# A change to a kernel

A Trainium2 kernel in raw Bass. Each change is traced through the code before it is run; then its result is given, and at the end why.

## The inputs

From the reference program:

~~~python
kernel_name = 'mk_early_fusion_d1_tok_img1024_r4_bf4429'
~~~

The reference program's inputs, by name, type and shape:

~~~text
x: float32 [64, 3, 96, 96]
txt: float32 [64, 32, 256]
L0_tok_W: float32 [768, 256]
L0_tok_b: float32 [256]
L0_tok_class_token: float32 [1, 1, 256]
L0_tok_pos_emb: float32 [1, 37, 256]
L0_attn_W_Q: float32 [256, 256]
L0_attn_W_K: float32 [256, 256]
L0_attn_W_V: float32 [256, 256]
L0_attn_W_O: float32 [256, 256]
L0_ffn_w_gate: float32 [8, 256]
L0_ffn_w_in: float32 [8, 1024, 256]
L0_ffn_w_out: float32 [8, 256, 1024]
~~~

## The kernel

This version passes the check below. Parts that the changes do not touch are left out, as marked.

~~~python
from contextlib import ExitStack
import concourse.bass as bass
from concourse import mybir
ALU = mybir.AluOpType
ACT = mybir.ActivationFunctionType
AX_X = mybir.AxisListType.X
F32 = mybir.dt.float32
F32R = mybir.dt.float32r
BF16 = mybir.dt.bfloat16
U32 = mybir.dt.uint32
P = 128
B, CIN, IMG, PATCH = 64, 3, 96, 16
NPATCH = (IMG // PATCH) ** 2
TXT = 32
S = 1 + NPATCH + TXT
D, H, E, HID = 256, 16, 8, 1024
HD = D // H
DC = D // P
KP = CIN * PATCH * PATCH // P
JC = HID // P
EPS = 1e-5
TILES = (S + 1) // 2
PATCH_TILES = NPATCH // 2
XSLOT = 6
SP1 = S + 1
HC = H // DC
QUAD = 4
GS = 4
GT = GS * S
GROUPS = B // GS
STEPS = GS * DC
VW = 2 * HD + 2
NBIAS = S + 6
def after(engine, semaphore, value):
    if isinstance(value, int) and value <= 0:
        return
    engine.wait_ge(semaphore, value)
def fusion_block(nc, x_t, base, posb, sel, w_patch, w_qkv, w_o, w_g, w_in, w_out, ident_d, bias_l_d, bias_r_d,
                 head_mask_d, iota_d, out):
    ctx = ExitStack()
    with ctx:
        def sb(name, shape, dt=F32):
            return ctx.enter_context(nc.sbuf_tensor(name, shape, dt))
        def sem(name):
            return ctx.enter_context(nc.semaphore(name))
        hid = sb("hid", [P, TILES, D])
        feat = sb("feat", [P, DC, B, S])
        feat_flat = feat[:].rearrange("p c b t -> p c (b t)")
        feat_tb = feat[:].rearrange("p c b t -> p c t b")
# ... lines 50 to 65 left out
        gtmp = sb("gtmp", [P, 8, E])
        gidx = sb("gidx", [P, E], U32)
        psum = ctx.enter_context(nc.psum_tensor("psum", [P, 8, 512], F32))
# ... lines 69 to 87 left out
        ot_ready, me_ready, me_hi_done, me_done = sem("ot_ready"), sem("me_ready"), sem("me_hi_done"), sem("me_done")
        ot_done = sem("ot_done")
        kbd_ready = sem("kbd_ready")
        s_ready, max_done, shifted_ready = sem("s_ready"), sem("max_done"), sem("shifted_ready")
        probs_ready, pt_ready, pt_hi_done, pt_lo_done = (sem("probs_ready"), sem("pt_ready"), sem("pt_hi_done"),
                                                         sem("pt_lo_done"))
        pv_ready, otmp_ready, o_read, on_ready = sem("pv_ready"), sem("otmp_ready"), sem("o_read"), sem("on_ready")
        of_hi, of_lo = sem("of_hi"), sem("of_lo")
        wo_ready, mid_ready = sem("wo_ready"), sem("mid_ready")
        n2_ready, x2t_ready, x2_hi, x2_lo = sem("n2_ready"), sem("x2t_ready"), sem("x2_hi_done"), sem("x2_lo_done")
        g_ready, g_read, gd_ready, ge_ready, gates_ready = (sem("g_ready"), sem("g_read"), sem("gd_ready"),
                                                            sem("ge_ready"), sem("gates_ready"))
        moe_ready, moe_read = sem("moe_ready"), sem("moe_read")
        out_done = sem("out_done")
        early = ExitStack()
        xs = early.enter_context(nc.sbuf_tensor("xs", [P, XSLOT, KP, P], F32))
        wp = early.enter_context(nc.sbuf_tensor("wp", [P, KP, D], F32))
        posb_s = early.enter_context(nc.sbuf_tensor("posb_s", [3, TILES, D], F32))
        sel_s = early.enter_context(nc.sbuf_tensor("sel_s", [3, 2, P], F32))
        raw_qkv = early.enter_context(nc.sbuf_tensor("raw_qkv", [P, DC, 3 * D], F32))
        raw_o = early.enter_context(nc.sbuf_tensor("raw_o", [P, DC, D], F32))
        raw_g = early.enter_context(nc.sbuf_tensor("raw_g", [P, DC, E], F32))
        early.close()
        late = ExitStack()
        def lsb(name, shape, dt=F32):
            return late.enter_context(nc.sbuf_tensor(name, shape, dt))
        of_h, of_l = lsb("of_h", [P, 2, DC, P], F32R), lsb("of_l", [P, 2, DC, P], F32R)
        x2_h, x2_l = lsb("x2_h", [P, 2, DC, P], F32R), lsb("x2_l", [P, 2, DC, P], F32R)
        acc = lsb("acc", [P, 2, D])
        late.close()
        mid = ExitStack()
        def msb(name, shape, dt=F32):
            return mid.enter_context(nc.sbuf_tensor(name, shape, dt))
# ... lines 121 to 126 left out
        rowmax = msb("rowmax", [S, 2, HC])
        probs = msb("probs", [S, 2, HC * SP1])
# ... lines 129 to 135 left out
        PAIRS = TILES // 2
        PATCH_PAIRS = PATCH_TILES // 2
        LAST = TILES - 1
        def token_columns(view, pair, j):
            if isinstance(pair, int):
                tile = 2 * pair + j
                if tile == PATCH_TILES:
                    return view[:, :, 0:NPATCH + 2:NPATCH + 1, :]
                if tile == LAST:
                    return view[:, :, S - 1:S, :]
                first = 2 * tile + (1 if tile < PATCH_TILES else 0)
                return view[:, :, first:first + 2, :]
            raise ValueError(pair)
        def looped_columns(view, pair, j, patch):
            return view[:, :, bass.ds(pair * 4 + 2 * j + (1 if patch else 0), 2), :]
        def pairs(engine, step):
            step(0, lambda v, j: token_columns(v, 1, j))
            with engine.Fori(1, PATCH_PAIRS - 1) as n:
                step(n, lambda v, j: looped_columns(v, n + 1, j, True))
            step(PATCH_PAIRS - 1, lambda v, j: token_columns(v, PATCH_PAIRS, j))
            with engine.Fori(PATCH_PAIRS, PAIRS - 1) as n:
                step(n, lambda v, j: looped_columns(v, n + 1, j, False))
            step(PAIRS - 1, lambda v, j: token_columns(v, PAIRS, j))
        E_BANK, T_BANK = 0, XSLOT // 2
        ROUNDS = PATCH_TILES // XSLOT
        PB = XSLOT // 2
        def embed_bank(slot):
            return psum[:, E_BANK + slot, :].rearrange("p (j d) -> p j d", j=2)
        def turned_bank(slot):
            return psum[:, T_BANK + slot, :].rearrange("p (c j r) -> p c j r", c=DC, j=2)
        PT_BANK, O_BANK, M_BANK = 4, 6, 7
        M = psum[:, M_BANK, :]
        def last_bank_free(pe, g, kind, step, last_group=False):
# ... lines 169 to 188 left out
        def projected(pe, g, step):
            semaphore = (q_ready, k_ready, vt_ready, v_ready)[step // 2]
            pe.wait_ge(semaphore, g * 2 + (step % 2 + 1))
        def group_pairs(engine, group):
            with engine.Fori(0, (GROUPS - 2) // 2) as r:
                group(r * 2 + 1, 1, r)
                group(r * 2 + 2, 0, r + 1)
        def group_columns(g):
            if isinstance(g, int):
                return feat_flat[:, :, g * GT:(g + 1) * GT]
            return feat_flat[:, :, bass.ds(g * GT, GT)]
        def sample_columns(sample):
            if isinstance(sample, int):
                return feat_flat[:, :, sample * S:(sample + 1) * S]
            return feat_flat[:, :, bass.ds(sample * S, S)]
        def me_slice(t, e, half):
            if isinstance(e, int):
                return t[:, half, e, :]
            return t[:, half, bass.ds(e, 1), :].rearrange("p o d -> p (o d)")
        def pt_banks():
            return psum[0:S, PT_BANK:PT_BANK + 2, 0:QUAD * SP1].rearrange("p b (h q) -> p b h q", q=SP1)[:, :, :, 0:S]
        def o_bank():
            return psum[0:S, O_BANK, 0:HC * VW].rearrange("p (h v) -> p h v", v=VW)
        @block.sync
        def _(sp):
            sp.dma_start(wp[:], w_patch).then_inc(w_in_sem, 16)
            sp.dma_start(posb_s[:], posb).then_inc(w_in_sem, 16)
            sp.dma_start(sel_s[:], sel).then_inc(w_in_sem, 16)
            for n in range(XSLOT // 2):
                sp.dma_start(xs[:, 2 * n:2 * n + 2], x_t[2 * n:2 * n + 2].rearrange("i p c t -> p i c t")
                             ).then_inc(x_in[n], 16)
            sp.dma_start(ident[:], ident_d).then_inc(c_in, 16)
            sp.dma_start(head_mask[:], head_mask_d).then_inc(c_in, 16)
            sp.dma_start(iota[:], iota_d).then_inc(c_in, 16)
            sp.dma_start(bias_l[:], bias_l_d).then_inc(c_in, 16)
            sp.dma_start(bias_r[:], bias_r_d).then_inc(c_in, 16)
            with sp.Fori(1, PATCH_TILES // XSLOT) as r:
                for n in range(XSLOT // 2):
                    sp.wait_ge(emb_ready, r * PB + (n + 1 - PB))
                    sp.dma_start(xs[:, 2 * n:2 * n + 2],
                                 x_t[bass.ds(r * XSLOT + 2 * n, 2)].rearrange("i p c t -> p i c t")
                                 ).then_inc(x_in[n], 16)
            sp.dma_start(hid[:, PATCH_TILES:LAST, :], base[0:(LAST - PATCH_TILES) * P].rearrange(
                "(i p) d -> p i d", p=P)).then_inc(base_in, 16)
            sp.dma_start(hid[0:B, LAST, :], base[(LAST - PATCH_TILES) * P:]).then_inc(base_in, 16)
            sp.dma_start(raw_qkv[:], w_qkv).then_inc(wq_in, 16)
            sp.dma_start(raw_o[:], w_o).then_inc(wq_in, 16)
            sp.dma_start(raw_g[:], w_g).then_inc(wq_in, 16)
            sp.dma_start(win_s[:], w_in[0]).then_inc(exp_in, 16)
            sp.dma_start(wout_s[:], w_out[0]).then_inc(exp_in, 16)
            with sp.Fori(1, E) as e:
                sp.wait_ge(me_ready, e * 2)
                sp.dma_start(win_s[:], w_in[bass.ds(e, 1)].rearrange("e p j d -> p (e j) d")).then_inc(exp_in, 16)
                sp.dma_start(wout_s[:], w_out[bass.ds(e, 1)].rearrange("e p j d -> p (e j) d")).then_inc(exp_in, 16)
            def store(n, token_of):
                for j in range(2):
                    sp.wait_ge(moe_read, n * (2 * E) + E * (j + 1))
                    for u in range(2):
                        src = hid[B * u:B * u + B, bass.ds(n * 2 + j, 1), :].rearrange("b o d -> b (o d)")
                        sp.dma_start(out[:, token_of(j, u), :].rearrange("b o d -> b (o d)"), src
                                     ).then_inc(out_done, 16)
            with sp.Fori(0, PATCH_PAIRS) as n:
                store(n, lambda j, u: bass.ds(n * 4 + (2 * j + u + 1), 1))
            store(PATCH_PAIRS, lambda j, u: [slice(0, 1), slice(NPATCH + 1, NPATCH + 2)][u] if j == 0
                  else slice(2 * PATCH_TILES + 2 + u, 2 * PATCH_TILES + 3 + u))
            with sp.Fori(PATCH_PAIRS + 1, PAIRS) as n:
                store(n, lambda j, u: bass.ds(n * 4 + (2 * j + u), 1))
            sp.wait_ge(moe_read, E * TILES)
            sp.dma_start(out[:, S - 1, :], hid[0:B, LAST, :]).then_inc(out_done, 16)
            sp.wait_ge(out_done, 16 * S)
        @block.tensor
        def _(pe):
            mm = nc.tensor.matmul
            def mm3(dst, l_hi, l_lo, r_hi, r_lo, start, stop):
                mm(dst, l_hi, r_hi, start=start, stop=False)
                mm(dst, l_lo, r_hi, start=False, stop=False)
                return mm(dst, l_hi, r_lo, start=False, stop=stop)
            def position(tile):
                if isinstance(tile, int):
                    return posb_s[:, tile, :]
                return posb_s[:, bass.ds(tile, 1), :].rearrange("p o d -> p (o d)")
# ... lines 270 to 320 left out
            def misc(g, step):
                if step < 3 * DC:
                    project(g, step)
                else:
                    turn_v(g, step - 3 * DC)
            def scores(par, step, s):
                c, sample = step % DC, step // DC
                pe.wait_ge(kbd_ready, s + 1)
                after(pe, shifted_ready, s - 1)
                for quad in range(HC // QUAD):
                    dst = psum[0:S, 2 * c + quad, 0:QUAD * SP1]
                    lhs = slice(sample * S, (sample + 1) * S)
                    hs = slice(quad * QUAD, (quad + 1) * QUAD)
                    b0 = (c * HC + quad * QUAD) * SP1
                    mm(dst, bias_l[:], bias_r[:, b0:b0 + QUAD * SP1], start=True, stop=False)
                    last = mm3(dst, qt_hi[:, par, c, lhs], qt_lo[:, par, c, lhs],
                               kbd_hi[:, c, hs, :].rearrange("p h k -> p (h k)"),
                               kbd_lo[:, c, hs, :].rearrange("p h k -> p (h k)"), False, True)
                last.then_inc(s_ready, 1)
            def turn_probs(step, s):
                c = step % DC
                pe.wait_ge(probs_ready, s + 1)
                after(pe, pt_lo_done, s)
                for h in range(HC):
# ... lines 345 to 369 left out
            def group(g, par, e, last_group=False):
                for step in range(STEPS):
                    s = g * STEPS + step
                    nxt = (step + 1) % STEPS
                    if not (last_group and step == STEPS - 1):
                        if nxt == 0:
                            pe.wait_ge(q_ready, g * DC + 2 * DC)
                        scores(par if nxt else 1 - par, nxt, s + 1)
                    turn_probs(step, s)
                    if step % 2 and not (isinstance(g, int) and g == 0 and step == 1):
                        last_bank_free(pe, g, "out", step, last_group)
                        turn_out(g * GS + (step // 2 - 1))
                    if not (isinstance(g, int) and g == 0 and step == 0):
                        weigh(par if step else 1 - par, (step - 1) % STEPS, s - 1)
                    if step == 2:
                        last_bank_free(pe, g, "expert", step, last_group)
                        expert(e, par)
                    if not last_group:
                        last_bank_free(pe, g, "proj", step)
                        misc(g + 1, step)
                    if step == 0:
                        pe.wait_ge(v_ready, g * 2 + 2)
# ... lines 392 to 427 left out
                               wg_hi[:, c, :], wg_lo[:, c, :], c == 0, c == DC - 1)
                last.then_inc(g_ready, 1)
            def experts(i, j, e2, rows=P):
                after(pe, moe_read, i * E + (2 * e2 + 2 - E))
                for c in range(DC):
                    last = mm3(psum[0:rows, e2, :], x2_h[:, j, c, 0:rows], x2_l[:, j, c, 0:rows],
                               me_hi[:, c, 2 * e2:2 * e2 + 2, :].rearrange("p e d -> p (e d)"),
                               me_lo[:, c, 2 * e2:2 * e2 + 2, :].rearrange("p e d -> p (e d)"),
                               c == 0, c == DC - 1)
                last.then_inc(moe_ready, 1)
            def tile3(i, j, rows=P, next_rows=P):
                if next_rows:
                    out_projection(i + 1, 1 - j, next_rows)
                experts(i, j, 0, rows)
                experts(i, j, 1, rows)
                if next_rows:
                    turn_mid(i + 1, 1 - j, next_rows)
                experts(i, j, 2, rows)
                if next_rows:
                    gate(i + 1, 1 - j, next_rows)
                experts(i, j, 3, rows)
            def pair3(n, columns):
                last_pair = isinstance(n, int) and n == PAIRS - 1
                tile3(n * 2, 0)
                tile3(n * 2 + 1, 1, next_rows=B if last_pair else P)
# ... lines 453 to 458 left out
        def _(act):
            nc.scalar.preload_act_table_set("natural_log_exp_and_others")
            def copy(dst, src, scale=1.0):
                return nc.scalar.activation(dst, src, ACT.Copy, scale=scale)
            def guess(n, j=0, width=2, rows=P):
                act.wait_ge(var_ready, n + 1)
                v, lg, g = (root[0:rows, k, j:j + width] for k in range(3))
                nc.scalar.activation(lg, v, ACT.Ln).then_inc(log_ready, 1)
                act.wait_ge(log_ready, n + 1)
                nc.scalar.activation(g, lg, ACT.Exp, scale=-0.5).then_inc(guess_ready, 1)
            def embedded(n, slot):
                act.wait_ge(emb_ready, n + 1)
                copy(hid[:, bass.ds(n * 2, 2), :], embed_bank(slot)).then_inc(emb_read, 1)
            def turned(n, slot, dst):
                act.wait_ge(normed_used, n + 1)
                copy(dst, turned_bank(slot).rearrange("p c j (t b) -> p c (j t) b", b=B)).then_inc(feat_ready, 1)
            def patch_columns(n):
                return feat_tb[:, :, bass.ds(n * 4 + 1, 4), :]
# ... lines 477 to 502 left out
            def split(g):
                after(act, proj_ready, g * STEPS + (3 * DC - STEPS))
                copy(xg_hi[:], group_columns(g)).then_inc(xs_hi, 1)
            def misc(g, par, step):
                if step < 2 * DC:
                    act.wait_ge(proj_ready, g * STEPS + (step + 1))
                    if step < DC:
                        copy(qt_hi[:, par, step, :], M[:, 0:GT], HD ** -0.5).then_inc(proj_hi, 1)
                    else:
                        copy(kt_hi[:, par, step - DC, :, 0:S], M[:, 0:GT].rearrange("p (s t) -> p s t", s=GS)).then_inc(proj_hi, 1)
                elif step < 3 * DC:
                    act.wait_ge(proj_ready, g * STEPS + (step + 1))
                    copy(vt[:, step - 2 * DC, :], M[:, 0:GT]).then_inc(vt_ready, 1)
                else:
                    act.wait_ge(proj_ready, g * STEPS + (step + 1))
                    half = step - 3 * DC
                    copy(v2[:, par, 2 * half:2 * half + 2, :, 0:HD],
                         M[0:S, :].rearrange("p (s h d) -> p s h d", s=2, h=H)).then_inc(proj_hi, 1)
            def exponentials(step, s):
                c = step % DC
                act.wait_ge(shifted_ready, s + 1)
                nc.scalar.activation(probs[:, c, :], probs[:, c, :], ACT.Exp).then_inc(probs_ready, 1)
            def probs_hi(step, s):
                c = step % DC
                act.wait_ge(pt_ready, s + 1)
                after(act, pv_ready, s - 1)
                copy(pt_hi[:, c, :, 0:S].rearrange("p (b h) q -> p b h q", b=2), pt_banks()).then_inc(pt_hi_done, 1)
            def out_low(s):
                act.wait_ge(pv_ready, s + 1)
                after(act, o_read, s)
                copy(otmp[:], o_bank()[:, :, HD:2 * HD]).then_inc(otmp_ready, 1)
            def out_turned(sample):
                act.wait_ge(ot_ready, sample + 1)
                copy(sample_columns(sample), M[:, 0:DC * S].rearrange("p (c t) -> p c t", c=DC)
                     ).then_inc(ot_done, 1)
            def expert(g, e, par):
                act.wait_ge(me_ready, g + 1)
                copy(me_slice(me_hi, e, par), M[:, 0:D]).then_inc(me_hi_done, 1)
            def group(g, par, e, last_group=False):
                for step in range(STEPS):
                    s = g * STEPS + step
                    if step == 0 and not last_group:
                        split(g + 1)
                    probs_hi(step, s)
                    if not (last_group and step == STEPS - 1):
                        exponentials((step + 1) % STEPS, s + 1)
                    if step % 2 and not (isinstance(g, int) and g == 0 and step == 1):
                        out_turned(g * GS + (step // 2 - 1))
                    if not (isinstance(g, int) and g == 0 and step == 0):
                        out_low(s - 1)
                    if step == 2:
                        expert(g, e, par)
                    if not last_group:
                        misc(g + 1, 1 - par, step)
            act.wait_ge(feat_ready, PAIRS + 1)
            act.wait_ge(w_lo_ready, 3)
            act.wait_ge(pads_ready, 3)
# ... lines 560 to 567 left out
            out_turned(B - 1)
            def spread(i, j, src):
                after(act, wo_ready, i - 1)
                copy(of_h[:, j].rearrange("p c (t b) -> p c t b", b=B)[:, :, 0:src.shape[2], :], src
                     ).then_inc(of_hi, 1)
            def mid_hi(i, j, rows=P):
                act.wait_ge(x2t_ready, i + 1)
                after(act, moe_ready, i * 4 - 4)
                copy(x2_h[:, j, :, 0:rows], psum[:, 5, 0:D].rearrange("p (c r) -> p c r", c=DC)[:, :, 0:rows]
                     ).then_inc(x2_hi, 1)
            def gate_exp(i, rows=P):
                act.wait_ge(gd_ready, i + 1)
                nc.scalar.activation(gtmp[0:rows, 2, 1:2], gtmp[0:rows, 2, 0:1], ACT.Exp).then_inc(ge_ready, 1)
            def prepare(i, j, rows=P):
                guess(i + (PAIRS + 1), j, 1, rows)
                mid_hi(i, j, rows)
                gate_exp(i, rows)
            def pair3(n, columns):
                last_pair = isinstance(n, int) and n == PAIRS - 1
                spread(n * 2 + 2, 0, columns(feat_tb, 0))
                prepare(n * 2 + 1, 1)
                if not last_pair:
                    spread(n * 2 + 3, 1, columns(feat_tb, 1))
                prepare(n * 2 + 2, 0, B if last_pair else P)
            act.wait_ge(me_done, GROUPS)
            act.wait_ge(ot_done, B)
            for j in range(2):
                spread(j, j, token_columns(feat_tb, 0, j))
            prepare(0, 0)
            pairs(act, pair3)
        @block.gpsimd
        def _(pool):
            pool.wait_ge(feat_ready, PAIRS + 1)
            pool.wait_ge(w_lo_ready, 3)
            nc.gpsimd.memset(kt_hi[:, :, :, :, S:SP1].bitcast(F32), 0.0).then_inc(pads_ready, 1)
            nc.gpsimd.memset(kt_lo[:, :, :, :, S:SP1].bitcast(F32), 0.0).then_inc(pads_ready, 1)
            nc.gpsimd.memset(v2[:, :, :, :, 2 * HD:VW].bitcast(F32), 1.0).then_inc(pads_ready, 1)
            pool.wait_ge(pads_ready, 3)
            pool.wait_ge(c_in, 80)
            def spread_keys(g, par, step, s):
                c, sample = step % DC, step // DC
                if sample == 0:
                    pool.wait_ge(k_ready, g * DC + DC)
                after(pool, s_ready, s - 1)
                mask = head_mask[:].rearrange("p (h o) -> p h o", o=1).to_broadcast([P, HC, SP1])
                for dst, src in ((kbd_hi, kt_hi), (kbd_lo, kt_lo)):
                    k = src[:, par, c, sample, :].rearrange("p (o k) -> p o k", o=1).to_broadcast([P, HC, SP1])
                    last = nc.gpsimd.tensor_tensor(out=dst[:, c], in0=k, in1=mask, op=ALU.mult)
                last.then_inc(kbd_ready, 1)
            def group(g, par, e, last_group=False):
                for step in range(STEPS):
                    later = (step + 2) % STEPS
                    s = g * STEPS + step + 2
                    if step + 2 < STEPS:
                        spread_keys(g, par, later, s)
                    elif not last_group:
                        spread_keys(g + 1, 1 - par, later, s)
            spread_keys(0, 0, 0, 0)
            spread_keys(0, 0, 1, 1)
            group(0, 0, 0)
            group_pairs(pool, group)
            group(GROUPS - 1, 1, E - 1, last_group=True)
        @block.vector
        def _(dve):
            tt = nc.vector.tensor_tensor
            def hid_tile(n, j, rows=P):
                if isinstance(n, int):
                    return hid[0:rows, 2 * n + j, :]
                return hid[0:rows, bass.ds(n * 2 + j, 1), :].rearrange("p o d -> p (o d)")
            def moments(stats_ready, count, total, tiles):
                for j, r, source in tiles:
                    last = nc.vector.bn_stats(stats[0:r, j, :], source)
                last.then_inc(stats_ready, 1)
                dve.wait_ge(c_in, 80)
                dve.wait_ge(stats_ready, count)
                for j, r, source in tiles:
                    last = nc.vector.bn_aggr(mv[0:r, j, :], stats[0:r, j, :])
                last.then_inc(aggr_ready, 1)
                dve.wait_ge(aggr_ready, total + 1)
                j0, r = tiles[0][0], tiles[0][1]
                nc.vector.tensor_scalar_add(root[0:r, 0, j0:j0 + len(tiles)], mv[0:r, j0:j0 + len(tiles), 1], EPS
                                            ).then_inc(var_ready, 1)
# ... lines 650 to 672 left out
            def class_rows():
                dve.wait_ge(emb_ready, PATCH_PAIRS + 1)
                tt(out=hid_tile(PATCH_PAIRS, 0, B), in0=embed_bank(0)[0:B, 0, :], in1=hid_tile(PATCH_PAIRS, 0, B),
                   op=ALU.add).then_inc(emb_read, 1)
            def split_weights():
                dve.wait_ge(w_hi_ready, 3)
                for lo, raw, hi in ((wqkv_lo, raw_qkv, wqkv_hi), (wo_lo, raw_o, wo_hi), (wg_lo, raw_g, wg_hi)):
                    tt(out=lo[:], in0=raw[:], in1=hi[:], op=ALU.subtract).then_inc(w_lo_ready, 1)
# ... lines 681 to 690 left out
            def split(g):
                dve.wait_ge(xs_hi, g + 1)
                tt(out=xg_lo[:], in0=group_columns(g), in1=xg_hi[:], op=ALU.subtract).then_inc(xs_lo, 1)
            def misc(g, par, step):
                if step < DC:
                    dve.wait_ge(proj_hi, g * 6 + (step + 1))
                    nc.vector.scalar_tensor_tensor(out=qt_lo[:, par, step, :], in0=M[:, 0:GT], scalar=HD ** -0.5,
                                                   in1=qt_hi[:, par, step, :], op0=ALU.mult, op1=ALU.subtract
                                                   ).then_inc(q_ready, 1)
                    return "q"
                if step < 2 * DC:
                    dve.wait_ge(proj_hi, g * 6 + (step + 1))
                    tt(out=kt_lo[:, par, step - DC, :, 0:S], in0=M[:, 0:GT].rearrange("p (s t) -> p s t", s=GS),
                       in1=kt_hi[:, par, step - DC, :, 0:S], op=ALU.subtract).then_inc(k_ready, 1)
                elif step >= 3 * DC:
                    half = step - 3 * DC
                    dve.wait_ge(proj_hi, g * 6 + (2 * DC + half + 1))
                    tt(out=v2[:, par, 2 * half:2 * half + 2, :, HD:2 * HD],
                       in0=M[0:S, :].rearrange("p (s h d) -> p s h d", s=2, h=H),
                       in1=v2[:, par, 2 * half:2 * half + 2, :, 0:HD], op=ALU.subtract).then_inc(v_ready, 1)
            def shift(step, s):
                c = step % DC
                dve.wait_ge(s_ready, s + 1)
                sc = psum[0:S, 2 * c:2 * c + 2, 0:QUAD * SP1].rearrange("p b (h k) -> p b h k", k=SP1)
                mx = rowmax[:, c, :].rearrange("p (b h) -> p b h", b=2)
                nc.vector.tensor_reduce(out=mx, in_=sc[:, :, :, 0:S], op=ALU.max, axis=AX_X).then_inc(max_done, 1)
                dve.wait_ge(max_done, s + 1)
                after(dve, pt_ready, s - 1)
                tt(out=probs[:, c, :].rearrange("p (b h k) -> p b h k", b=2, k=SP1), in0=sc,
                   in1=mx.rearrange("p b (h o) -> p b h o", o=1).to_broadcast([S, 2, QUAD, SP1]),
                   op=ALU.subtract).then_inc(shifted_ready, 1)
            def probs_lo(step, s):
                c = step % DC
                dve.wait_ge(pt_hi_done, s + 1)
                tt(out=pt_lo[:, c, :, 0:S].rearrange("p (b h) q -> p b h q", b=2), in0=pt_banks(),
                   in1=pt_hi[:, c, :, 0:S].rearrange("p (b h) q -> p b h q", b=2), op=ALU.subtract
                   ).then_inc(pt_lo_done, 1)
            def normalise(step, s, sample_turned):
                c = step % DC
                dve.wait_ge(otmp_ready, s + 1)
                after(dve, on_ready, s)
                nc.vector.reciprocal(rden[:, c, :], o_bank()[:, :, 2 * HD])
                tt(out=osum[:], in0=o_bank()[:, :, 0:HD], in1=otmp[:], op=ALU.add).then_inc(o_read, 1)
                dve.wait_ge(o_read, s + 1)
                if sample_turned is not None:
                    after(dve, ot_ready, sample_turned)
                tt(out=o_nat[:, c * P:(c + 1) * P].rearrange("p (h d) -> p h d", h=HC), in0=osum[:],
                   in1=rden[:, c, :].rearrange("p (h o) -> p h o", o=1).to_broadcast([S, HC, HD]), op=ALU.mult
                   ).then_inc(on_ready, 1)
# ... lines 740 to 743 left out
            def group(g, par, e, last_group=False):
                for step in range(STEPS):
                    s = g * STEPS + step
                    if step == 0 and not last_group:
                        split(g + 1)
                    if not (last_group and step == STEPS - 1):
                        shift((step + 1) % STEPS, s + 1)
                    probs_lo(step, s)
                    if not (isinstance(g, int) and g == 0 and step == 0):
                        normalise((step - 1) % STEPS, s - 1, g * GS + (step - 1) // 2)
                    if step == 2:
                        expert(g, e, par)
                    if not last_group:
                        misc(g + 1, 1 - par, step)
            split(0)
            for step in range(STEPS):
                misc(0, 0, step)
            shift(0, 0)
            group(0, 0, 0)
            group_pairs(dve, group)
            group(GROUPS - 1, 1, E - 1, last_group=True)
            normalise(STEPS - 1, GROUPS * STEPS - 1, B - 1)
            def spread(i, j, src):
                dve.wait_ge(of_hi, i + 1)
                r = src.shape[2]
                tt(out=of_l[:, j].rearrange("p c (t b) -> p c t b", b=B)[:, :, 0:r, :], in0=src,
                   in1=of_h[:, j].rearrange("p c (t b) -> p c t b", b=B)[:, :, 0:r, :], op=ALU.subtract
                   ).then_inc(of_lo, 1)
            base_chain = 3 * (PAIRS + 1)
            def middle(i, j, tile, rows=P):
                dve.wait_ge(wo_ready, i + 1)
                after(dve, moe_read, i * E - E)
                tt(out=acc[0:rows, j, :], in0=psum[0:rows, 4, 0:D], in1=tile, op=ALU.add).then_inc(mid_ready, 1)
                dve.wait_ge(mid_ready, i + 1)
                moments(stats3, i + 1, i + (PAIRS + 1), [(j, rows, acc[0:rows, j, :])])
            def norm2(i, j, rows=P):
                normalised(i * CH + base_chain, i + (PAIRS + 1), [(j, rows, acc[0:rows, j, :])], lambda: None,
                           n2_ready)
            CH = 9
            def mid_lo(i, j, rows=P):
                dve.wait_ge(x2_hi, i + 1)
                view = psum[:, 5, 0:D].rearrange("p (c r) -> p c r", c=DC)[:, :, 0:rows]
                tt(out=x2_l[:, j, :, 0:rows], in0=view, in1=x2_h[:, j, :, 0:rows], op=ALU.subtract
                   ).then_inc(x2_lo, 1)
            def gates(i, j, rows=P):
                r = slice(0, rows)
                chain = i * CH + base_chain
                n = [3]
                def link(ins):
                    n[0] += 1
                    ins.then_inc(dve_chain, 1)
                    dve.wait_ge(dve_chain, chain + n[0])
                dve.wait_ge(g_ready, i + 1)
                nc.vector.tensor_copy(gtmp[r, 0, :], psum[r, 6, 0:E]).then_inc(g_read, 1)
                dve.wait_ge(c_in, 80)
                dve.wait_ge(g_read, i + 1)
                link(nc.vector.max(gtmp[r, 1, :], gtmp[r, 0, :]))
                tt(out=gtmp[r, 2, 0:1], in0=gtmp[r, 1, 1:2], in1=gtmp[r, 1, 0:1], op=ALU.subtract
                   ).then_inc(gd_ready, 1)
                link(nc.vector.max_index(gidx[r, :], gtmp[r, 1, :], gtmp[r, 0, :]))
                nc.vector.tensor_copy(gtmp[r, 3, 0:2], gidx[r, 0:2])
                dve.wait_ge(ge_ready, i + 1)
                link(nc.vector.tensor_scalar_add(gtmp[r, 4, 0:1], gtmp[r, 2, 1:2], 1.0))
                link(nc.vector.reciprocal(gtmp[r, 4, 1:2], gtmp[r, 4, 0:1]))
                tt(out=gtmp[r, 4, 2:3], in0=gtmp[r, 2, 1:2], in1=gtmp[r, 4, 1:2], op=ALU.mult)
                link(nc.vector.tensor_scalar(gtmp[r, 5, :], iota[r, :], gtmp[r, 3, 0:1], gtmp[r, 4, 1:2],
                                             ALU.is_equal, ALU.mult))
                link(nc.vector.tensor_scalar(gtmp[r, 0, :], iota[r, :], gtmp[r, 3, 1:2], gtmp[r, 4, 2:3],
                                             ALU.is_equal, ALU.mult))
                tt(out=gtmp[r, 6 + j, :], in0=gtmp[r, 5, :], in1=gtmp[r, 0, :], op=ALU.add).then_inc(gates_ready, 1)
            def combine(i, j, tile, experts, rows=P):
                for e in experts:
                    if e % 2 == 0:
                        dve.wait_ge(moe_ready, i * 4 + (e // 2 + 1))
                    if e == 0:
                        dve.wait_ge(gates_ready, i + 1)
                    else:
                        dve.wait_ge(moe_read, i * E + e)
                    nc.vector.scalar_tensor_tensor(out=acc[0:rows, j, :] if e < E - 1 else tile,
                                                   in0=psum[0:rows, e // 2, (e % 2) * D:(e % 2 + 1) * D],
                                                   scalar=gtmp[0:rows, 6 + j, e:e + 1], in1=acc[0:rows, j, :],
                                                   op0=ALU.mult, op1=ALU.add).then_inc(moe_read, 1)
            def tile3(n, j, rows=P, next_rows=P, ahead=None):
                i = n * 2 + j
                tile = hid_tile(n, j, rows)
                if ahead is not None:
                    spread(i + 2, j, ahead)
                if next_rows:
                    middle(i + 1, 1 - j, hid_tile(n + j, 1 - j, next_rows), next_rows)
                combine(i, j, tile, (0, 1), rows)
                if next_rows:
                    norm2(i + 1, 1 - j, next_rows)
                combine(i, j, tile, (2, 3), rows)
                if next_rows:
                    mid_lo(i + 1, 1 - j, next_rows)
                combine(i, j, tile, (4, 5), rows)
                if next_rows:
                    gates(i + 1, 1 - j, next_rows)
                combine(i, j, tile, (6, 7), rows)
            def pair3(n, columns):
                last_pair = isinstance(n, int) and n == PAIRS - 1
                tile3(n, 0, ahead=columns(feat_tb, 0))
                tile3(n, 1, next_rows=B if last_pair else P, ahead=None if last_pair else columns(feat_tb, 1))
            for j in range(2):
                spread(j, j, token_columns(feat_tb, 0, j))
            middle(0, 0, hid_tile(0, 0))
            norm2(0, 0)
            mid_lo(0, 0)
# ... lines 852 to 869 left out
    for n, part in enumerate(parts(slopes)):
        left[S + n] = q
        right[S + n] = -part[:, None]
    for n, part in enumerate(parts(slopes[:, None] * k.astype(np.float32)[None, :])):
# ... lines 874 to 883 left out
def kernel(x, txt, L0_tok_W, L0_tok_b, L0_tok_class_token, L0_tok_pos_emb, L0_attn_W_Q, L0_attn_W_K, L0_attn_W_V,
# ... lines 885 to 896 left out
    rows = np.zeros((2 * TILES, D), pos.dtype)
    rows[:NPATCH], rows[NPATCH] = pos[1:], pos[0]
    bias = np.broadcast_to(np.asarray(L0_tok_b).reshape(1, 1, D), (1, TILES, D))
    posb = np.concatenate([rows.reshape(TILES, 2, D).transpose(1, 0, 2), bias], axis=0)
    def by_row(w):
        return np.ascontiguousarray(w.reshape(-1, P, w.shape[1]).transpose(1, 0, 2))
# ... lines 903 to 917 left out
    for name in order:
        a = np.ascontiguousarray(inputs[name])
        arrays[f"in_{name}"] = a
        aps.append(nc.dram_tensor(f"in_{name}", a.shape, mb.dt.from_np(a.dtype), kind="ExternalInput").ap())
    out = nc.dram_tensor("out", (B, S, D), F32, kind="ExternalOutput").ap()
# ... lines 923 to 926 left out
~~~

## The check

Each version is built for the chip and then run in the instruction-level simulator with its race detector on. The run must end, and the outputs must be finite and agree with the reference within bounds. A version can fail by a data race, a semaphore race, a deadlock, NaN or inf, wrong values, a read of memory that it has not written, or a refusal by the build. The simulator fills memory that was never written with NaN and refuses most reads of bytes that still belong to an earlier tile.

## Change 1, to the kernel above

~~~diff
--- before.py
+++ after.py
@@ -31,6 +31,7 @@
 STEPS = GS * DC
 VW = 2 * HD + 2
 NBIAS = S + 6
+DVE_E = 4
 def after(engine, semaphore, value):
     if isinstance(value, int) and value <= 0:
         return
@@ -88,7 +89,7 @@
         ot_ready, me_ready, me_hi_done, me_done = sem("ot_ready"), sem("me_ready"), sem("me_hi_done"), sem("me_done")
         ot_done = sem("ot_done")
         kbd_ready = sem("kbd_ready")
-        s_ready, max_done, shifted_ready = sem("s_ready"), sem("max_done"), sem("shifted_ready")
+        s_ready, max_done = sem("s_ready"), sem("max_done")
         probs_ready, pt_ready, pt_hi_done, pt_lo_done = (sem("probs_ready"), sem("pt_ready"), sem("pt_hi_done"),
                                                          sem("pt_lo_done"))
         pv_ready, otmp_ready, o_read, on_ready = sem("pv_ready"), sem("otmp_ready"), sem("o_read"), sem("on_ready")
@@ -98,6 +99,7 @@
         g_ready, g_read, gd_ready, ge_ready, gates_ready = (sem("g_ready"), sem("g_read"), sem("gd_ready"),
                                                             sem("ge_ready"), sem("gates_ready"))
         moe_ready, moe_read = sem("moe_ready"), sem("moe_read")
+        scaled_ready, part_ready, sum_ready = sem("scaled_ready"), sem("part_ready"), sem("sum_ready")
         out_done = sem("out_done")
         early = ExitStack()
         xs = early.enter_context(nc.sbuf_tensor("xs", [P, XSLOT, KP, P], F32))
@@ -114,6 +116,8 @@
         of_h, of_l = lsb("of_h", [P, 2, DC, P], F32R), lsb("of_l", [P, 2, DC, P], F32R)
         x2_h, x2_l = lsb("x2_h", [P, 2, DC, P], F32R), lsb("x2_l", [P, 2, DC, P], F32R)
         acc = lsb("acc", [P, 2, D])
+        scaled = lsb("scaled", [P, E - DVE_E, D])
+        part = lsb("part", [P, 2, D])
         late.close()
         mid = ExitStack()
         def msb(name, shape, dt=F32):
@@ -209,6 +213,10 @@
             return psum[0:S, PT_BANK:PT_BANK + 2, 0:QUAD * SP1].rearrange("p b (h q) -> p b h q", q=SP1)[:, :, :, 0:S]
         def o_bank():
             return psum[0:S, O_BANK, 0:HC * VW].rearrange("p (h v) -> p h v", v=VW)
+        def hid_tile(n, j, rows=P):
+            if isinstance(n, int):
+                return hid[0:rows, 2 * n + j, :]
+            return hid[0:rows, bass.ds(n * 2 + j, 1), :].rearrange("p o d -> p (o d)")
         @block.sync
         def _(sp):
             sp.dma_start(wp[:], w_patch).then_inc(w_in_sem, 16)
@@ -242,7 +250,7 @@
                 sp.dma_start(wout_s[:], w_out[bass.ds(e, 1)].rearrange("e p j d -> p (e j) d")).then_inc(exp_in, 16)
             def store(n, token_of):
                 for j in range(2):
-                    sp.wait_ge(moe_read, n * (2 * E) + E * (j + 1))
+                    sp.wait_ge(sum_ready, n * 2 + (j + 1))
                     for u in range(2):
                         src = hid[B * u:B * u + B, bass.ds(n * 2 + j, 1), :].rearrange("b o d -> b (o d)")
                         sp.dma_start(out[:, token_of(j, u), :].rearrange("b o d -> b (o d)"), src
@@ -253,7 +261,7 @@
                   else slice(2 * PATCH_TILES + 2 + u, 2 * PATCH_TILES + 3 + u))
             with sp.Fori(PATCH_PAIRS + 1, PAIRS) as n:
                 store(n, lambda j, u: bass.ds(n * 4 + (2 * j + u), 1))
-            sp.wait_ge(moe_read, E * TILES)
+            sp.wait_ge(sum_ready, TILES)
             sp.dma_start(out[:, S - 1, :], hid[0:B, LAST, :]).then_inc(out_done, 16)
             sp.wait_ge(out_done, 16 * S)
         @block.tensor
@@ -326,7 +334,7 @@
             def scores(par, step, s):
                 c, sample = step % DC, step // DC
                 pe.wait_ge(kbd_ready, s + 1)
-                after(pe, shifted_ready, s - 1)
+                after(pe, probs_ready, s - 1)
                 for quad in range(HC // QUAD):
                     dst = psum[0:S, 2 * c + quad, 0:QUAD * SP1]
                     lhs = slice(sample * S, (sample + 1) * S)
@@ -428,7 +436,10 @@
                                wg_hi[:, c, :], wg_lo[:, c, :], c == 0, c == DC - 1)
                 last.then_inc(g_ready, 1)
             def experts(i, j, e2, rows=P):
-                after(pe, moe_read, i * E + (2 * e2 + 2 - E))
+                if 2 * e2 < DVE_E:
+                    after(pe, moe_read, i * DVE_E + (2 * e2 + 2 - DVE_E))
+                else:
+                    after(pe, scaled_ready, i * (E - DVE_E) + (2 * e2 + 2 - E))
                 for c in range(DC):
                     last = mm3(psum[0:rows, e2, :], x2_h[:, j, c, 0:rows], x2_l[:, j, c, 0:rows],
                                me_hi[:, c, 2 * e2:2 * e2 + 2, :].rearrange("p e d -> p (e d)"),
@@ -520,8 +531,14 @@
                          M[0:S, :].rearrange("p (s h d) -> p s h d", s=2, h=H)).then_inc(proj_hi, 1)
             def exponentials(step, s):
                 c = step % DC
-                act.wait_ge(shifted_ready, s + 1)
-                nc.scalar.activation(probs[:, c, :], probs[:, c, :], ACT.Exp).then_inc(probs_ready, 1)
+                act.wait_ge(max_done, s + 1)
+                after(act, pt_ready, s - 1)
+                for h in range(HC):
+                    k0 = (h % QUAD) * SP1
+                    last = nc.scalar.activation(probs[:, c, h * SP1:h * SP1 + S],
+                                                psum[0:S, 2 * c + h // QUAD, k0:k0 + S], ACT.Exp,
+                                                bias=rowmax[:, c, h:h + 1])
+                last.then_inc(probs_ready, 1)
             def probs_hi(step, s):
                 c = step % DC
                 act.wait_ge(pt_ready, s + 1)
@@ -544,10 +561,10 @@
                     if step == 0 and not last_group:
                         split(g + 1)
                     probs_hi(step, s)
+                    if step % 2 and not (isinstance(g, int) and g == 0 and step == 1):
+                        out_turned(g * GS + (step // 2 - 1))
                     if not (last_group and step == STEPS - 1):
                         exponentials((step + 1) % STEPS, s + 1)
-                    if step % 2 and not (isinstance(g, int) and g == 0 and step == 1):
-                        out_turned(g * GS + (step // 2 - 1))
                     if not (isinstance(g, int) and g == 0 and step == 0):
                         out_low(s - 1)
                     if step == 2:
@@ -578,23 +595,37 @@
             def gate_exp(i, rows=P):
                 act.wait_ge(gd_ready, i + 1)
                 nc.scalar.activation(gtmp[0:rows, 2, 1:2], gtmp[0:rows, 2, 0:1], ACT.Exp).then_inc(ge_ready, 1)
-            def prepare(i, j, rows=P):
-                guess(i + (PAIRS + 1), j, 1, rows)
-                mid_hi(i, j, rows)
-                gate_exp(i, rows)
+            def scale(i, j, e2, rows=P):
+                act.wait_ge(moe_ready, i * 4 + (e2 + 1))
+                act.wait_ge(gates_ready, i + 1)
+                for e in (2 * e2, 2 * e2 + 1):
+                    after(act, part_ready, i * 3 - (0 if e == E - 1 else 1 if e == E - 2 else 2))
+                    nc.scalar.activation(scaled[0:rows, e - DVE_E, :],
+                                         psum[0:rows, e2, (e % 2) * D:(e % 2 + 1) * D], ACT.Copy,
+                                         scale=gtmp[0:rows, 6 + j, e:e + 1]).then_inc(scaled_ready, 1)
+            def tile3(i, j, rows=P, next_rows=P, ahead=None):
+                if ahead is not None:
+                    spread(i + 2, j, ahead)
+                if next_rows:
+                    guess(i + (PAIRS + 2), 1 - j, 1, next_rows)
+                    mid_hi(i + 1, 1 - j, next_rows)
+                scale(i, j, 2, rows)
+                if next_rows:
+                    gate_exp(i + 1, next_rows)
+                scale(i, j, 3, rows)
             def pair3(n, columns):
                 last_pair = isinstance(n, int) and n == PAIRS - 1
-                spread(n * 2 + 2, 0, columns(feat_tb, 0))
-                prepare(n * 2 + 1, 1)
-                if not last_pair:
-                    spread(n * 2 + 3, 1, columns(feat_tb, 1))
-                prepare(n * 2 + 2, 0, B if last_pair else P)
+                tile3(n * 2, 0, ahead=columns(feat_tb, 0))
+                tile3(n * 2 + 1, 1, next_rows=B if last_pair else P, ahead=None if last_pair else columns(feat_tb, 1))
             act.wait_ge(me_done, GROUPS)
             act.wait_ge(ot_done, B)
             for j in range(2):
                 spread(j, j, token_columns(feat_tb, 0, j))
-            prepare(0, 0)
+            guess(PAIRS + 1, 0, 1)
+            mid_hi(0, 0)
+            gate_exp(0)
             pairs(act, pair3)
+            tile3(LAST, 0, rows=B, next_rows=0)
         @block.gpsimd
         def _(pool):
             pool.wait_ge(feat_ready, PAIRS + 1)
@@ -627,13 +658,38 @@
             group(0, 0, 0)
             group_pairs(pool, group)
             group(GROUPS - 1, 1, E - 1, last_group=True)
+            def spread(i, j, src):
+                pool.wait_ge(of_hi, i + 1)
+                r = src.shape[2]
+                nc.gpsimd.tensor_tensor(out=of_l[:, j].rearrange("p c (t b) -> p c t b", b=B)[:, :, 0:r, :], in0=src,
+                                        in1=of_h[:, j].rearrange("p c (t b) -> p c t b", b=B)[:, :, 0:r, :],
+                                        op=ALU.subtract).then_inc(of_lo, 1)
+            def total(i, j, tile, rows=P):
+                p, q = part[0:rows, 0, :], part[0:rows, 1, :]
+                pool.wait_ge(scaled_ready, i * (E - DVE_E) + 2)
+                nc.gpsimd.tensor_tensor(out=p, in0=scaled[0:rows, 0, :], in1=scaled[0:rows, 1, :], op=ALU.add
+                                        ).then_inc(part_ready, 1)
+                pool.wait_ge(scaled_ready, i * (E - DVE_E) + 4)
+                nc.gpsimd.tensor_tensor(out=q, in0=scaled[0:rows, 2, :], in1=scaled[0:rows, 3, :], op=ALU.add
+                                        ).then_inc(part_ready, 1)
+                pool.wait_ge(part_ready, i * 3 + 2)
+                nc.gpsimd.tensor_tensor(out=p, in0=p, in1=q, op=ALU.add).then_inc(part_ready, 1)
+                pool.wait_ge(part_ready, i * 3 + 3)
+                pool.wait_ge(moe_read, i * DVE_E + DVE_E)
+                nc.gpsimd.tensor_tensor(out=tile, in0=p, in1=acc[0:rows, j, :], op=ALU.add).then_inc(sum_ready, 1)
+            def pair3(n, columns):
+                last_pair = isinstance(n, int) and n == PAIRS - 1
+                for j in range(2):
+                    if not (last_pair and j):
+                        spread(n * 2 + (2 + j), j, columns(feat_tb, j))
+                    total(n * 2 + j, j, hid_tile(n, j))
+            for j in range(2):
+                spread(j, j, token_columns(feat_tb, 0, j))
+            pairs(pool, pair3)
+            total(LAST, 0, hid_tile(PAIRS, 0, B), B)
         @block.vector
         def _(dve):
             tt = nc.vector.tensor_tensor
-            def hid_tile(n, j, rows=P):
-                if isinstance(n, int):
-                    return hid[0:rows, 2 * n + j, :]
-                return hid[0:rows, bass.ds(n * 2 + j, 1), :].rearrange("p o d -> p (o d)")
             def moments(stats_ready, count, total, tiles):
                 for j, r, source in tiles:
                     last = nc.vector.bn_stats(stats[0:r, j, :], source)
@@ -708,17 +764,14 @@
                     tt(out=v2[:, par, 2 * half:2 * half + 2, :, HD:2 * HD],
                        in0=M[0:S, :].rearrange("p (s h d) -> p s h d", s=2, h=H),
                        in1=v2[:, par, 2 * half:2 * half + 2, :, 0:HD], op=ALU.subtract).then_inc(v_ready, 1)
-            def shift(step, s):
+            def row_maxima(step, s):
                 c = step % DC
                 dve.wait_ge(s_ready, s + 1)
                 sc = psum[0:S, 2 * c:2 * c + 2, 0:QUAD * SP1].rearrange("p b (h k) -> p b h k", k=SP1)
                 mx = rowmax[:, c, :].rearrange("p (b h) -> p b h", b=2)
-                nc.vector.tensor_reduce(out=mx, in_=sc[:, :, :, 0:S], op=ALU.max, axis=AX_X).then_inc(max_done, 1)
-                dve.wait_ge(max_done, s + 1)
-                after(dve, pt_ready, s - 1)
-                tt(out=probs[:, c, :].rearrange("p (b h k) -> p b h k", b=2, k=SP1), in0=sc,
-                   in1=mx.rearrange("p b (h o) -> p b h o", o=1).to_broadcast([S, 2, QUAD, SP1]),
-                   op=ALU.subtract).then_inc(shifted_ready, 1)
+                after(dve, probs_ready, s - 1)
+                nc.vector.tensor_reduce(out=mx, in_=sc[:, :, :, 0:S], op=ALU.max, axis=AX_X, negate=True
+                                        ).then_inc(max_done, 1)
             def probs_lo(step, s):
                 c = step % DC
                 dve.wait_ge(pt_hi_done, s + 1)
@@ -747,7 +800,7 @@
                     if step == 0 and not last_group:
                         split(g + 1)
                     if not (last_group and step == STEPS - 1):
-                        shift((step + 1) % STEPS, s + 1)
+                        row_maxima((step + 1) % STEPS, s + 1)
                     probs_lo(step, s)
                     if not (isinstance(g, int) and g == 0 and step == 0):
                         normalise((step - 1) % STEPS, s - 1, g * GS + (step - 1) // 2)
@@ -758,21 +811,15 @@
             split(0)
             for step in range(STEPS):
                 misc(0, 0, step)
-            shift(0, 0)
+            row_maxima(0, 0)
             group(0, 0, 0)
             group_pairs(dve, group)
             group(GROUPS - 1, 1, E - 1, last_group=True)
             normalise(STEPS - 1, GROUPS * STEPS - 1, B - 1)
-            def spread(i, j, src):
-                dve.wait_ge(of_hi, i + 1)
-                r = src.shape[2]
-                tt(out=of_l[:, j].rearrange("p c (t b) -> p c t b", b=B)[:, :, 0:r, :], in0=src,
-                   in1=of_h[:, j].rearrange("p c (t b) -> p c t b", b=B)[:, :, 0:r, :], op=ALU.subtract
-                   ).then_inc(of_lo, 1)
             base_chain = 3 * (PAIRS + 1)
             def middle(i, j, tile, rows=P):
                 dve.wait_ge(wo_ready, i + 1)
-                after(dve, moe_read, i * E - E)
+                after(dve, sum_ready, i - 1)
                 tt(out=acc[0:rows, j, :], in0=psum[0:rows, 4, 0:D], in1=tile, op=ALU.add).then_inc(mid_ready, 1)
                 dve.wait_ge(mid_ready, i + 1)
                 moments(stats3, i + 1, i + (PAIRS + 1), [(j, rows, acc[0:rows, j, :])])
@@ -810,42 +857,33 @@
                                              ALU.is_equal, ALU.mult))
                 link(nc.vector.tensor_scalar(gtmp[r, 0, :], iota[r, :], gtmp[r, 3, 1:2], gtmp[r, 4, 2:3],
                                              ALU.is_equal, ALU.mult))
+                after(dve, scaled_ready, (i - 1) * (E - DVE_E))
                 tt(out=gtmp[r, 6 + j, :], in0=gtmp[r, 5, :], in1=gtmp[r, 0, :], op=ALU.add).then_inc(gates_ready, 1)
-            def combine(i, j, tile, experts, rows=P):
-                for e in experts:
-                    if e % 2 == 0:
-                        dve.wait_ge(moe_ready, i * 4 + (e // 2 + 1))
-                    if e == 0:
-                        dve.wait_ge(gates_ready, i + 1)
-                    else:
-                        dve.wait_ge(moe_read, i * E + e)
-                    nc.vector.scalar_tensor_tensor(out=acc[0:rows, j, :] if e < E - 1 else tile,
-                                                   in0=psum[0:rows, e // 2, (e % 2) * D:(e % 2 + 1) * D],
+            def combine(i, j, e2, rows=P):
+                dve.wait_ge(moe_ready, i * 4 + (e2 + 1))
+                dve.wait_ge(gates_ready, i + 1)
+                for e in (2 * e2, 2 * e2 + 1):
+                    if e:
+                        dve.wait_ge(moe_read, i * DVE_E + e)
+                    nc.vector.scalar_tensor_tensor(out=acc[0:rows, j, :],
+                                                   in0=psum[0:rows, e2, (e % 2) * D:(e % 2 + 1) * D],
                                                    scalar=gtmp[0:rows, 6 + j, e:e + 1], in1=acc[0:rows, j, :],
                                                    op0=ALU.mult, op1=ALU.add).then_inc(moe_read, 1)
-            def tile3(n, j, rows=P, next_rows=P, ahead=None):
+            def tile3(n, j, rows=P, next_rows=P):
                 i = n * 2 + j
-                tile = hid_tile(n, j, rows)
-                if ahead is not None:
-                    spread(i + 2, j, ahead)
                 if next_rows:
                     middle(i + 1, 1 - j, hid_tile(n + j, 1 - j, next_rows), next_rows)
-                combine(i, j, tile, (0, 1), rows)
+                combine(i, j, 0, rows)
                 if next_rows:
                     norm2(i + 1, 1 - j, next_rows)
-                combine(i, j, tile, (2, 3), rows)
+                combine(i, j, 1, rows)
                 if next_rows:
                     mid_lo(i + 1, 1 - j, next_rows)
-                combine(i, j, tile, (4, 5), rows)
-                if next_rows:
                     gates(i + 1, 1 - j, next_rows)
-                combine(i, j, tile, (6, 7), rows)
             def pair3(n, columns):
-                last_pair = isinstance(n, int) and n == PAIRS - 1
-                tile3(n, 0, ahead=columns(feat_tb, 0))
-                tile3(n, 1, next_rows=B if last_pair else P, ahead=None if last_pair else columns(feat_tb, 1))
-            for j in range(2):
-                spread(j, j, token_columns(feat_tb, 0, j))
+                tile3(n, 0)
+                tile3(n, 1, next_rows=B if isinstance(n, int) and n == PAIRS - 1 else P)
+            dve.wait_ge(ot_done, B)
             middle(0, 0, hid_tile(0, 0))
             norm2(0, 0)
             mid_lo(0, 0)
~~~

### Trace

1. Hunks in order.
- `DVE_E = 4`; `shifted_ready` goes; `scaled_ready`, `part_ready`, `sum_ready` arrive (two more semaphores net).
- `late` gains `scaled` [P,4,256] and `part` [P,2,256]; `hid_tile` moves outward.
- `store` and the last store wait on `sum_ready`.
- PE `scores` waits on `probs_ready`; `experts` waits on `moe_read` (banks 0, 1) or `scaled_ready` (banks 2, 3).
- ACT `exponentials` reads scores in banks 2c, 2c+1 with bias `rowmax`; `out_turned` moves ahead of it.
- ACT `prepare` becomes `scale` and `tile3`.
- Pool gains `spread` and `total`.
- DVE `shift` becomes `row_maxima` with `negate=True`; `spread` leaves; `middle`, `gates` and `combine` change.

2. Constants: S=69, SP1=70, TILES=35, PAIRS=17, LAST=34, HC=8, STEPS=8. Late grows by 4096+2048 bytes to 16384. It shares its base with early, where `xs` alone is 6·6·128·4 = 18432, so growth there costs nothing.

3. Score path. Could PE overwrite a bank ACT still reads? Step s uses banks of c = s%2. `after(pe, probs_ready, s - 1)` needs steps 0..s-2 exponentiated; s=2 needs 1 (step 0), s=101 needs 100 (step 99). ACT's eight activations share one increment on the last, and ACT is a strict FIFO per the Trainium skill's ScalarE/PSUM queue rule. DVE reads the bank before `max_done`, and ACT waits `max_done, s + 1`, so the two readers never meet in one bank.

4. `rowmax[:, c]` is rewritten at s after `probs_ready >= s-1`, so step s-2's bias reads are over. `probs[:, c]` is rewritten after `pt_ready >= s-1`, so `turn_probs` of s-2 is done. The old DVE wait on `pt_ready` moved along with the writer. Value: exp(score + (-max)), the same quantity. Index: head h at bank 2c+h//4, column (h%4)·70, matching the maxima view; bias is [69,1].

5. Pad column 69 of each head in `probs` is no longer written. Is it read? The inner lines of `turn_probs` are left out. The printed consumer `pt_banks` takes partitions 0:S and columns 0:S, which a 69-by-69 transpose fills; nothing printed reads the pad.

6. Could the reordering in ACT `group` deadlock? At step s ACT does `probs_hi(s)`, `out_turned`, `exponentials(s+1)`, `out_low(s-1)`. For s=3, `out_turned(0)` needs PE's `turn_out(0)`, which follows `turn_probs(3)`, and the inputs of sample 0 are steps 0 and 1, normalised by DVE in its steps 1 and 2. PE reaches it without `exponentials(4)`: `scores(4)` needs `probs_ready >= 3`, given by step 2. DVE `row_maxima(4)` needs the same 3, then `probs_lo(3)`, then `normalise(2)` after `out_low(2)`. No cycle in printed lines; `last_bank_free` is left out.

7. Expert banks. Tile i, e2=0: `moe_read >= 4i-2`; e2=1: 4i; e2=2: `scaled_ready >= 4i-2`; e2=3: 4i. For i=1 these are 2, 4, 2, 4: tile 0's readers of the same bank. Banks 0, 1 are read only by DVE, banks 2, 3 only by ACT.

8. `scaled` reuse. At i=1, e=4,5 wait `part_ready >= 1` (slots 0,1 consumed), e=6 waits 2, e=7 waits 3. At i=34: 100, 100, 101, 102. Tile 33's counts are 100, 101, 102. Closed.

9. `gtmp[6+j]` at tile i: `scaled_ready >= 4(i-1)` covers ACT's reads of tile i-2; DVE's own reads precede it. `acc[j]`: `sum_ready >= i-1` means `total(i-2)` ended. `total(i)` reads `acc` after `moe_read >= 4i+4`, all four DVE adds. `combine` waits 4i+1, 4i+2, 4i+3 between its steps.

10. Late-phase deadlock at tile i. DVE `middle(i+1)` needs `total(i-1)`, which needs ACT `scale(i-1,3)`, which needs PE `experts(i-1,3)`; those lie in the previous trip. In this trip: `norm2(i+1)`, PE `turn_mid`, ACT `mid_hi(i+1)`, DVE `mid_lo(i+1)`. PE `experts(i,2)` needs only the earlier `scale(i-1,2)`; then `gate(i+1)`, DVE `gates(i+1)`, ACT `gate_exp(i+1)` after `scale(i,2)`. DVE raises `gd_ready` before it waits `ge_ready`, and its wait `scaled_ready >= 4i` belongs to the finished trip. It flows.

11. Counts of `guess`: `i + (PAIRS + 2)` equals (i+1)+(PAIRS+1); the first call uses PAIRS+1. With i=33 it covers tile 34 at rows B. `spread` runs for 0, 1, then i+2 up to 34; the last pair skips j=1. ACT and Pool agree on 35 spreads.

12. Pool `spread` writes `of_l`, which overlaps mid. Its `of_hi` wait follows ACT's waits `me_done >= GROUPS` and `ot_done >= B`, hence the end of attention, and `after(act, wo_ready, i - 1)` covers PE's reads two tiles back. DVE's `acc` is covered by the added `dve.wait_ge(ot_done, B)` too. Pool operands are all SBUF; F32R output was already used for `kbd`.

13. `part`: the third add waits `3i+2`, the final add waits `3i+3`. Is `p` overwritten by the next tile's first add while the final add reads it? For tile i+1 < 34 the chain is `scale(i+1,2)` ← `experts(i+1,2)` ← `turn_mid(i+2)` ← `norm2(i+2)` ← `middle(i+2)`, which waits `sum_ready >= i+1`, given the `turn_mid` wait in left-out lines. For tile 34 there is no `middle(35)`, so nothing waits on `total(33)`'s final add. Both are Pool instructions. The Trainium skill's GPSIMD page has each core starting N+1 only after its own share of N, and both touch the same partitions, so each core reads before it writes. This is a write after read, not the stale read that page warns of across cores.

14. Stores: tile t waits `sum_ready >= t+1`; the last 35. Pool's tile write follows `middle`'s read of `hid` through `moe_read`. Every tile of `hid` gets one final add: acc + experts 0–3 from DVE, experts 4–7 from Pool.

15. Weighing. No certain fault appears. The riskiest new accesses are the tile-34 reuse of `part`, closed by per-core order, and ACT's direct score read, closed by `act.wait_ge(max_done, s + 1)` and `after(pe, probs_ready, s - 1)`. Residual risk is a pad read in left-out `turn_probs` or a stricter view of same-engine reuse. The forecast is a pass.

Verdict before the run: it passes the check (chance of passing: 77 in 100).

### Result

The version failed with a data race.

~~~text
RaceCondition: Single-core race (core 0)
WRITE(part) without proper synchronization with prior op READ(part) which is Pool instruction #435, but this WRITE is only synchronized with Pool instructions through #434.
Prior Instruction I-4489 :  PL TensorTensor wait:S[moe_read]>=136 out=[dt.float32@hid_set+8448:[[8960, 128], [1, 256]]] in=[dt.float32@part_set:[[512, 128], [1, 256]], dt.float32@acc_set+256:[[512, 128], [1, 256]]] op=AluOpType.add  update:S[sum_ready]++1
Current Instruction I-4491 :  PL TensorTensor wait:S[scaled_ready]>=138 out=[dt.float32@part_set:[[512, 64], [1, 256]]] in=[dt.float32@scaled_set:[[1024, 64], [1, 256]], dt.float32@scaled_set+256:[[1024, 64], [1, 256]]] op=AluOpType.add  update:S[part_ready]++1
~~~

## Trying a fix

Step 13 named this reuse and wrongly let it pass. The prior instruction's `moe_read` >= 136 is 33·4 + 4: the final add of `total(33)`, which reads `part` half 0. The current instruction's `scaled_ready` >= 138 is 34·4 + 2: the first add of `total(34)`, which overwrites that half. Pool has waited only for the third add of tile 33, through `part_ready` at 3·33 + 3, so Pool #435 is uncovered. Earlier tiles get the ordering through `middle`, but `middle(35)` does not exist. The change's line with `out=p` set it off. A repair can supply completion of the preceding final add, `sum_ready` >= i, before that write. Waiting in `total` covers every tile. Half 1 is already covered by `part_ready`.

~~~diff
--- before.py
+++ after.py
@@ -667,4 +667,5 @@
             def total(i, j, tile, rows=P):
                 p, q = part[0:rows, 0, :], part[0:rows, 1, :]
+                after(pool, sum_ready, i)
                 pool.wait_ge(scaled_ready, i * (E - DVE_E) + 2)
                 nc.gpsimd.tensor_tensor(out=p, in0=scaled[0:rows, 0, :], in1=scaled[0:rows, 1, :], op=ALU.add
~~~

Tile 34 now waits for `sum_ready` >= 34, which only the completed final add of tile 33 can give, so its read of `part` precedes the overwrite. Tile 0 skips the wait, and tile 1 needs one increment. No deadlock arises, because Pool issued each awaited add earlier. The remaining risk is a fault after tile 34's first add, but its later writes are covered by `part_ready` and `moe_read`, so a pass is likely. Chance of passing: 93 in 100.

The patched version passed the check.

The run confirms that the added wait ends the reported race and that nothing it had hidden fails; the patched version was not run on a chip. The patch cures the fault with a real semaphore order. For earlier tiles the order already held, so all that it gives up is the overlap of tile 34's first add with tile 33's final add. No other printed place needs mending.

## Why change 1 failed

The rule is the race detector's: a Pool write must be tied by a semaphore wait or an explicit drain to the earlier Pool read of the same bytes, and program order on the Pool queue does not count.

Earlier tiles have that tie indirectly. In its `tile3` for tile i+1, before `scale(i+1, 2)`, ACT runs `guess` for tile i+2. Its `var_ready` comes from `middle(i+2)`, which waited `sum_ready >= i+1`, raised by the last add of `total(i)`. `tile3(LAST, 0, rows=B, next_rows=0)` has no `guess`, so tile 34's `scaled_ready` proves nothing about tile 33's sum. Before the change there was no `part`, and DVE did the whole sum with `moe_read` waits between its adds.

On a chip the race looks harmless (not run). Both operands start at partition 0, so each core that has a share in the overwrite holds the same 16 partitions in both instructions, and the Trainium skill's GPSIMD reference has a core start the next instruction only after its own share. The skill's hazard is a read of another core's partitions. Only the checker objects.

The trace in hindsight. Step 13 went wrong. It found the exact pair, then closed it with "each core reads before it writes". That argument concerns the chip, while the check runs a race detector; it was assumed, untested, that the detector accepts Pool program order for a write after a read. The new code itself waits `pool.wait_ge(part_ready, i * 3 + 3)` between two Pool adds, a sign that same-engine pairs here are tied by semaphores, and no such wait follows the last add. The patched version supplies one.

Step 13 also rested the earlier tiles on `turn_mid` waits that are left out. Printed lines suffice: `guess` waits `var_ready`, which `middle(i+2)` raises after `sum_ready`. Step 9 closed DVE's own reads of `gtmp` by order alone; there the order does exist by semaphore, because `middle(i)` waits for `total(i-2)`, which waited `moe_read`. Step 15 repeats the false closure. The counts of steps 7, 8, 11 and 14 hold on recount.

To carry over. When a scratch buffer is reused across trips on one Pool queue, find a semaphore path from its last reader to the next writer, and repeat this for the final trip, where the look-ahead work that carried the path is dropped. Per-core order on the chip does not satisfy this race detector.
